# A change to a kernel

A Trainium2 kernel in raw Bass. Each change is traced through the code before it is run; then its result is given, and at the end why.

## The inputs

From the reference program:

~~~python
kernel_name = 'mk_vit_tower_cls_d1_tok_img1024_r4_d450f7'
~~~

The reference program's inputs, by name, type and shape:

~~~text
x: float32 [128, 3, 224, 224]
cls_tok: float32 [1, 1, 256]
L0_tok_W: float32 [256, 768]
L0_tok_b: float32 [256]
L0_attn_W_DQ: float32 [128, 16]
L0_attn_W_UQ: float32 [16, 128]
L0_attn_W_DKV: float32 [256, 16]
L0_attn_W_UKV: float32 [32, 256]
L0_attn_W_QR: float32 [64, 16]
L0_attn_W_KR: float32 [64, 16]
L0_attn_W_O: float32 [16, 16]
L0_attn_q_norm_w: float32 [16]
L0_attn_k_norm_w: float32 [16]
L0_ffn_cn_w1: float32 [256, 256]
L0_ffn_cn_b1: float32 [256]
L0_ffn_cn_w2: float32 [256, 128]
L0_ffn_cn_b2: float32 [128]
L0_ffn_cn_w3: float32 [128, 64]
L0_ffn_cn_b3: float32 [64]
L0_ffn_cn_w4: float32 [64, 1]
L0_ffn_cn_b4: float32 [1]
L0_ffn_gc_w1: float32 [256, 128]
L0_ffn_gc_b1: float32 [128]
L0_ffn_gc_w2: float32 [128, 64]
L0_ffn_gc_b2: float32 [64]
L0_ffn_gc_w3: float32 [64, 1]
L0_ffn_gc_b3: float32 [1]
L0_ffn_adaptive_range: float32 [1]
~~~

## The kernel

This version passes the check below. Parts that the changes do not touch are left out, as marked.

~~~python
from contextlib import ExitStack
import concourse.bass as bass
from concourse import mybir
F32 = mybir.dt.float32
BF16 = mybir.dt.bfloat16
F32R = mybir.dt.float32r
ALU = mybir.AluOpType
ACT = mybir.ActivationFunctionType
AX = mybir.AxisListType
P = 128
D = 256
FT = D // P
H = 16
HD = D // H
SLOT = 32
HG = H // 4
LN_EPS = 1e-5
RMS_EPS = 1.1920929e-07
NEG = -1e30
CYCLES = 3
# ... lines 21 to 26 left out
def build(nc, a, out):
    B, _, KT, NP = a["x"].shape
    T = NP + 1
    TS = [P, T - P]
    T1 = TS[1]
    TE = T + T % 2
# ... lines 33 to 36 left out
    G1, G2 = a["gc_w1"].shape[1], a["gc_w2"].shape[1]
    N2 = 2 * T
    h1_dram = nc.dram_tensor("h1_scratch", (B, T, D), F32, kind="Internal").ap()
    ctx = ExitStack()
    with ctx:
        def sb(name, shape, dt=F32):
            return ctx.enter_context(nc.sbuf_tensor(name, shape, dt))
        def sem(name):
            return ctx.enter_context(nc.semaphore(name))
        ps = ctx.enter_context(nc.psum_tensor("ps", [P, 8, 512], F32))
# ... lines 47 to 51 left out
        ident = sb("ident", [P, P])
# ... lines 53 to 57 left out
        power = sb("power", [P, 2 * H])
# ... lines 59 to 67 left out
        cn_w1 = sb("cn_w1", [P, FT, F1])
# ... lines 69 to 76 left out
        gc_w1 = sb("gc_w1", [P, FT, G1])
        gc_w2 = sb("gc_w2", [G1, G2])
        gc_w3 = sb("gc_w3", [G2, 1])
        gc_w3r = sb("gc_w3r", [G2, P])
        gc_b1 = sb("gc_b1", [G1, 1])
        gc_b2 = sb("gc_b2", [G2, 1])
        gc_b3 = sb("gc_b3", [P, 2])
        ar = sb("ar", [P, 1])
        sign = sb("sign", [P, 1])
        c_tf = sb("c_tf", [P, 1])
# ... lines 87 to 111 left out
        p0 = sb("p0", [P, 4, 4, T])
        p1 = sb("p1", [P, 4, 4, T1])
        ctxT = sb("ctxT", [P, HG, T])
        rden = sb("rden", [P, 2, H])
        att = sb("att", [P, 2, D])
        hl = sb("hl", [P, 2, 2, 2, D])
        hk = sb("hk", [P, 2, 2, 2, D])
        st2 = sb("st2", [P, 2, 4, 6])
        mv2 = sb("mv2", [P, 2, 4, 2])
# ... lines 121 to 127 stand in the diff
        gth = sb("gth", [P, 2, 2])
        alpha = sb("alpha", [P, 2, 2])
        a1 = sb("a1", [P, 2, F1 // P, N2])
        a2 = sb("a2", [F2, 2, N2])
        a3 = sb("a3", [F3, 2, N2])
        th = sb("th", [P, 2, N2])
        cs = sb("cs", [P, 2, N2])
        u0 = sb("u0", [P, 2, N2])
        u1 = sb("u1", [P, 2, N2])
        SA, SB, TT, TK, W = 0, (1, 2), (3, 4), 5, (6, 7)
# ... lines 138 to 143 left out
        s_cv = sem("dve_constants")
# ... lines 145 to 189 left out
        att_ready = sem("att_ready")
        h1_ready = sem("h1_ready")
        pool_waits = sem("pool_waits")
        dve_waits = sem("dve_waits")
        def two(name):
            return [sem(f"{name}_c{c}") for c in range(2)]
        hl_loaded, hk_loaded, out_stored = two("hl_loaded"), two("hk_loaded"), two("out_stored")
        bn2_done, mv2_ready, ve2_done, rstd2_done, hn2_ready = (
            two("bn2"), two("mv2"), two("ve2"), two("rstd2"), two("hn2"))
# ... lines 199 to 207 stand in the diff
            (tok_add[:, 0, :], a["tok_b"].partition_broadcast(P)),
            (tok_add[:, 1, :], a["tok_b"].partition_broadcast(P)),
            (wk_row[:], a["wk"].partition_broadcast(P)),
            (wq_row[:], a["wq"].partition_broadcast(P)),
            (wdq[:], a["wdq"]), (wuqT[:], a["wuqT"]), (wdkv[:], a["wdkv"]), (wukvT[:], a["wukvT"]),
            (wqr[:], a["wqr"]), (wkr[:], a["wkr"]), (woT[:], a["woT"]),
            (cn_w1[:], a["cn_w1"].rearrange("(t p) m -> p t m", p=P)),
# ... lines 215 to 219 left out
            (cn_b4[:, 0:1], a["cn_b4"].partition_broadcast(P)),
            (gc_w1[:], a["gc_w1"].rearrange("(t p) m -> p t m", p=P)),
            (gc_w2[:], a["gc_w2"]), (gc_w3[:], a["gc_w3"]),
            (gc_b1[:], a["gc_b1"].rearrange("(p o) -> p o", o=1)),
            (gc_b2[:], a["gc_b2"].rearrange("(p o) -> p o", o=1)),
# ... lines 225 to 231 stand in the diff
            step(1, 1, True, True)
            with eng.Fori(0, B // 2 - 1) as i:
                step(i * 2 + 2, 0, True, True)
                step(i * 2 + 3, 1, True, True)
            step(B, 0, False, True)
# ... lines 237 to 239 left out
        def _(sp):
            for dst, src in small_w:
                sp.dma_start(dst, src).then_inc(s_w, 16)
            sp.wait_ge(s_w, N_W - 16)
            sp.dma_start(tok_add[0:1, 0, :], a["cls"]).then_inc(s_w, 16)
            def load_x(m, par):
                sp.dma_start(xb[:, par, :, 1:T], a["x"][m]).then_inc(x_loaded[par], 16)
            def store_h1(m, par):
                sp.wait_ge(h1_ready, m * 2 + 1)
                sp.dma_start(h1_dram[m, 0:P, :], h1[:, par, 0, :]).then_inc(h1_stored[par], 16)
                sp.wait_ge(h1_ready, m * 2 + 2)
                sp.dma_start(h1_dram[m, P:T, :], h1[0:T1, par, 1, :]).then_inc(h1_stored[par], 16)
            load_x(0, 0)
            load_x(1, 1)
            sp.wait_ge(s_cv, 1)
            sp.wait_ge(s_pwc, 5)
            for n in range(8):
                sp.dma_start(w_qkv[HD * n:HD * n + HD, :, n, :], small[:, :, :]).then_inc(s_blk, 16)
            with sp.Fori(0, B // 2 - 1) as i:
                for par in range(2):
                    sp.wait_ge(tok_done, i * 4 + 2 * par + 2)
                    load_x(i * 2 + 2 + par, par)
                    store_h1(i * 2 + par, par)
            store_h1(B - 2, 0)
            store_h1(B - 1, 1)
            for par in range(2):
                sp.wait_ge(h1_stored[par], 16 * B)
            def load2(dst, i, c, s):
                for t in range(2):
                    src = h1_dram[:, t * P:t * P + TS[t], :].rearrange("(g n) p d -> g p n d", n=2)
                    sp.dma_start(dst[0:TS[t], c, t, :, :], src[i * 2 + c]).then_inc(s[c], 16)
            for c in range(2):
                load2(hl, 0, c, hl_loaded)
                load2(hk, 0, c, hk_loaded)
            def store_out(i, c):
                for t in range(2):
# ... lines 276 to 294 stand in the diff
            g.memset(ident[:], 0.0).then_inc(s_cp, 1)
            g.memset(mask0[:], 0.0).then_inc(s_cp, 1)
            g.memset(mask1[:], 0.0).then_inc(s_cp, 1)
            g.memset(sign[:], 1.0).then_inc(s_cp, 1)
            g.memset(power[:], -0.5).then_inc(s_cp, 1)
            g.memset(rms_eps[:], RMS_EPS).then_inc(s_cp, 1)
            pool.wait_ge(s_cp, 6)
            g.affine_select(out=ident[:], in_=ident[:], compare_op=ALU.not_equal, fill=1.0, base=0,
# ... lines 303 to 309 left out
            def wait(semaphore, value):
                pool.wait_ge(semaphore, value).then_inc(pool_waits, 1)
            def norm(m, t):
                M = TS[t]
                n = m * 2 + t + 1
                wait(mv_ready, n)
                g.tensor_scalar(ve[:M, t, :], mv[:M, t, 1:2], LN_EPS, None, ALU.add).then_inc(ve_done, 1)
                pool.wait_ge(ve_done, n)
                g.tensor_tensor(rstd[:M, t, :], ve[:M, t, :], power[:M, 0:1], ALU.pow).then_inc(rstd_done, 1)
            def k_sum(m, par, t):
# ... lines 320 to 324 left out
                g.tensor_tensor(k, k, wk, ALU.mult).then_inc(kw_done, 1)
                pool.wait_ge(kw_done, n)
                g.tensor_tensor(k, k, qkv[:M, par, t, R, :, 0:HD], ALU.add).then_inc(k_ready, 1)
            def low_parts(m, par, t):
# ... lines 329 to 331 left out
                g.tensor_tensor(q2[:M, t, :, 1, :], qkv[:M, par, t, Q, :, 0:HD], q2[:M, t, :, 0, :].bitcast(F32),
                                ALU.subtract).then_inc(q2_ready, 1)
                pool.wait_ge(k_high, n)
                g.tensor_tensor(k2[:M, t, :, 2, :], qkv[:M, par, t, K, :, 0:HD], k2[:M, t, :, 0, :].bitcast(F32),
                                ALU.subtract).then_inc(k2_ready, 1)
            def select(m, i):
                wait(e_done, m * 12 + 3 * i + 2)
# ... lines 339 to 341 left out
                wait(e_done, m * 12 + 3 * i + 3)
# ... lines 343 to 345 left out
            def residual(m, par):
                for t in range(2):
                    M = TS[t]
                    pool.wait_ge(att_ready, m * 2 + t + 1)
# ... lines 350 to 353 left out
            def step(n, par, new, old):
# ... lines 355 to 359 left out
                if new:
                    k_sum(n, par, 0)
                if old:
                    select(n - 1, 1)
                    select(n - 1, 2)
                if new:
                    low_parts(n, par, 0)
                if old:
                    select(n - 1, 3)
                if new:
                    k_sum(n, par, 1)
                    low_parts(n, par, 1)
                if old:
                    residual(n - 1, 1 - par)
# ... lines 374 to 408 stand in the diff
            def copy(o, i_):
                return s.activation(o, i_, ACT.Copy)
            def exps(m, i):
                for jj in range(2):
                    act.wait_ge(t_done, m * 12 + 3 * i + jj + 1)
                    s.activation(p0[:, i, 2 * jj:2 * jj + 2, :],
                                 ps[:, TT[jj], 0:2 * TE].rearrange("p (a b) -> p a b", b=TE)[:, :, 0:T],
# ... lines 416 to 419 left out
            def hnT_copy(m, t):
                act.wait_ge(hnT_done, m * 2 + t + 1)
                a, b = t * P, t * P + TS[t]
                copy(hnT[:, :, a:b], ps[:, W[1 - t], 0:N2].rearrange("p (f n) -> p f n", f=FT)[:, :, a:b])\
                    .then_inc(hnT_ready, 1)
            def qkv_copy(m, par, t, f):
# ... lines 426 to 429 left out
                copy(qkv[:M, par, t, :, 8 * f:8 * f + 8, 0:HD], bank).then_inc(qkv_ready, 1)
            def rms(m, t):
# ... lines 432 to 437 left out
                s.activation(rs[:M, t, :], ls[:M, t, :], ACT.Exp, scale=-0.5).then_inc(rs_ready, 1)
            def high_parts(m, par, t):
                M = TS[t]
                n = m * 2 + t + 1
                for src, dst, normed, high in ((Q, q2[:M, t, :, 0:3:2, :], qk_normed, q_high),
# ... lines 443 to 445 left out
                    copy(dst, x_.to_broadcast([M, H, 2, HD])).then_inc(high, 1)
# ... lines 447 to 455 left out
            def step(n, par, new, old):
# ... lines 457 to 476 left out
                if old:
                    exps(n - 1, 3)
                if new:
                    rms(n, 1)
                if old:
                    ctx1(n - 1)
                if new:
                    high_parts(n, par, 1)
            s.add_instruction(mybir.InstLoadActFuncSet(name=nc.get_next_instruction_name(), ins=[], outs=[],
                                                       engine=s.engine, act_func_set_id=LN_EXP_SET))
            act.wait_ge(s_cv, N_CV)
            act.wait_ge(s_cp, 10)
            images(act, step)
# ... lines 490 to 506 stand in the diff
                    for mt in range(2):
                        act.wait_ge(l_done[c], n + mt + 1)
                        s.activation(a1[:, c, mt, :], ps[:, 4 * c + mt, 0:N2], ACT.Gelu,
                                     bias=cn_b1[:, mt:mt + 1]).then_inc(l_ready[c], 1)
                elif l == 1:
                    act.wait_ge(l_done[c], n + 3)
                    s.activation(a2[:, c, :], ps[:, 4 * c + 2, 0:N2], ACT.Gelu, bias=cn_b2[:, 0:1])\
                     .then_inc(l_ready[c], 1)
                elif l == 2:
                    act.wait_ge(l_done[c], n + 4)
                    s.activation(a3[:, c, :], ps[:F3, 4 * c + 3, 0:N2], ACT.Gelu, bias=cn_b3[:, 0:1])\
                     .then_inc(l_ready[c], 1)
                else:
# ... lines 520 to 534 stand in the diff
            v.memset(w_qkv[:], 0.0).then_inc(s_cv, 1)
            v.memset(qkv[:], 0.0).then_inc(s_cv, 1)
            v.memset(xb[:, :, :, 0:1], 0.0).then_inc(s_cv, 1)
            v.memset(mxT[:].bitcast(F32), 0.0).then_inc(s_cv, 1)
            v.memset(q2[:].bitcast(F32), 0.0).then_inc(s_cv, 1)
            v.memset(k2[:].bitcast(F32), 0.0).then_inc(s_cv, 1)
            dve.wait_ge(s_cv, 2)
            v.memset(qkv[:, :, :, V, :, HD:HD + 1].rearrange("p a t h o -> p (a t) h o"), 1.0).then_inc(s_cv, 1)
            dve.wait_ge(s_w, N_W)
            v.tensor_scalar(wq_row[:], wq_row[:], float(HD) ** -0.5, None, ALU.mult).then_inc(s_cv, 1)
# ... lines 545 to 550 stand in the diff
            v.tensor_copy(gc_w3r[:], gc_w3[:, 0:1].to_broadcast([G2, P]))
            v.tensor_scalar(cn_b4[:, 1:2], cn_b4[:, 0:1], 0.5, None, ALU.mult)
            v.tensor_scalar(gc_b3[:, 1:2], gc_b3[:, 0:1], 0.5, None, ALU.mult)
            v.tensor_scalar(c_tf[:], sign[:], ar[:, 0:1], 0.3, ALU.mult, ALU.mult).then_inc(s_cv, 1)
            v.tensor_scalar(c_gf[:], sign[:], ar[:, 0:1], 0.7, ALU.mult, ALU.mult).then_inc(s_cv, 1)
            v.tensor_scalar(c_base[:], sign[:], 0.1, None, ALU.mult).then_inc(s_cv, 1)
# ... lines 557 to 560 left out
            v.tensor_tensor(small[:, R, :], ps[:HD, 3, 0:HD], wq_row[:HD, :], ALU.mult).then_inc(s_pwc, 1)
            dve.wait_ge(s_pw, 5)
            v.tensor_copy(small[:, V, :], ps[:HD, 4, 0:HD]).then_inc(s_pwc, 1)
            def embed(m, par, t):
                M = TS[t]
# ... lines 566 to 570 left out
            def stats(m, par, t):
# ... lines 572 to 574 left out
                v.bn_stats(st[:M, t, :], h[:M, par, t, :]).then_inc(bn_done, 1)
                dve.wait_ge(bn_done, n).then_inc(dve_waits, 1)
                v.bn_aggr(mv[:M, t, :], st[:M, t, :]).then_inc(mv_ready, 1)
            def hn_apply(m, par, t):
                M = TS[t]
                dve.wait_ge(rstd_done, m * 2 + t + 1)
                v.tensor_scalar(hn[:M, t, :], h[:M, par, t, :], mv[:M, t, 0:1], rstd[:M, t, :],
                                ALU.subtract, ALU.mult).then_inc(hn_ready, 1)
            def mxT_copy(m):
                dve.wait_ge(mx_transposed, m + 1)
                v.tensor_copy(mxT[:H, 0:T], ps[:H, TT[0], 0:T]).then_inc(mxT_ready, 1)
# ... lines 586 to 590 left out
            def rms_mul(m, par, t):
# ... lines 592 to 598 left out
                v.tensor_tensor(y2[:M, t, :], y, y, ALU.mult).then_inc(y2_ready, 1)
                dve.wait_ge(xh_ready, n)
                dve.wait_ge(y2_ready, n)
                v.tensor_tensor(y2[:M, t, :], y2[:M, t, :], xh[:M, t, :], ALU.mult).then_inc(y2x_ready, 1)
# ... lines 603 to 608 left out
                v.tensor_tensor(qk, qk, r, ALU.mult).then_inc(qk_normed, 1)
# ... lines 610 to 618 left out
            def attend(m):
                for t in range(2):
# ... lines 621 to 628 left out
                    v.tensor_tensor(att[:M, t, :].rearrange("p (h d) -> p h d", d=HD), c[:, :, 0:HD], r,
                                    ALU.mult).then_inc(att_ready, 1)
            def maxima(m, i):
                n = m * 12 + 3 * i
                dve.wait_ge(s_done, n + 1)
                v.tensor_reduce(mx[:, 0, head(i, 0)[2]:head(i, 3)[2] + 1:2], ps[:, SA, :].rearrange("p (a b) -> p a b", b=P),
                                AX.X, ALU.max, negate=True).then_inc(s_max, 1)
                for jj in range(2):
                    dve.wait_ge(s_done, n + 2 + jj)
                    v.tensor_reduce(mx[:T1, 1, head(i, 2 * jj)[2]:head(i, 2 * jj + 1)[2] + 1:2],
                                    ps[:T1, SB[jj], 0:2 * TE].rearrange("p (a b) -> p a b", b=TE),
                                    AX.X, ALU.max, negate=True).then_inc(s_max, 1)
            def step(n, par, new, old):
# ... lines 642 to 653 left out
                if new:
                    embed(n, par, 1)
                    stats(n, par, 1)
                if old:
                    maxima(n - 1, 3)
                    mxT_copy(n - 1)
                if new:
                    hn_apply(n, par, 1)
                    for t in range(2):
                        rms_sum(n, t)
                        rms_mul(n, par, t)
                if old:
                    ctx0(n - 1)
# ... lines 667 to 722 stand in the diff
            pe.wait_ge(s_w, N_W)
            t_.matmul(ps[:HD, 0, 0:HD], wdq[:], wuqT[:], start=True, stop=True).then_inc(s_pw, 1)
            for c in range(2):
                mm = t_.matmul(ps[:HD, 1, 0:HD], wdkv[:, c, :], wukvT[:, c, 0:HD], start=c == 0, stop=c == 1)
            mm.then_inc(s_pw, 1)
            for c in range(2):
                mm = t_.matmul(ps[:HD, 2, 0:HD], wukvT[:, c, HD:2 * HD], wdkv[:, c, :], start=c == 0, stop=c == 1)
            mm.then_inc(s_pw, 1)
            t_.matmul(ps[:HD, 3, 0:HD], wkr[:], wqr[:], start=True, stop=True).then_inc(s_pw, 1)
            pe.wait_ge(s_pwc, 3)
            t_.matmul(ps[:HD, 4, 0:HD], a_v[:], woT[:], start=True, stop=True).then_inc(s_pw, 1)
            pe.wait_ge(s_cv, N_CV)
            pe.wait_ge(s_pwc, 5)
            pe.wait_ge(s_cp, 10)
            def tok(m, par, t, ks=None):
                M = TS[t]
                for k in range(KT) if ks is None else ks:
                    mm = t_.matmul(ps[:M, W[0], 0:D], xb[:, par, k, t * P:t * P + M], w_tok[:, k, :],
                                   start=k == 0, stop=k == KT - 1)
                if ks is None or KT - 1 in ks:
                    mm.then_inc(tok_done, 1)
            def mx_transpose(m):
                for t in range(2):
                    M = TS[t]
                    mm = t_.transpose(ps[:H, TT[0], t * P:t * P + M], mx[:M, t, :], ident[:M, :M])
                mm.then_inc(mx_transposed, 1)
            def hn_transpose(m, t):
                M = TS[t]
                pe.wait_ge(hn_ready, m * 2 + t + 1)
                for f in range(FT):
                    mm = t_.transpose(ps[:, W[1 - t], f * T + t * P:f * T + t * P + M],
                                      hn[:M, t, f * P:f * P + P], ident[:M, :M])
                mm.then_inc(hnT_done, 1)
# ... lines 756 to 759 left out
            def scoresT(m, i):
                n = m * 12 + 3 * i
                again = i > 0 or later(m, 1)
                def bank(b, ks, width, keys, queries):
# ... lines 764 to 768 left out
                    for x_, k in enumerate(ks):
                        rows, j, h = head(i, k)
                        mm = t_.matmul(ps[:M, b, x_ * width:x_ * width + width],
                                       ident_r[:, h:h + 1].to_broadcast([P, M]), mxT[:, queries],
                                       start=False, stop=k == ks[-1])
                    mm.then_inc(t_done, 1)
# ... lines 775 to 781 left out
            def pv(m, par, jj):
                pe.wait_ge(m_done, m * 8 + 4 * jj + 4)
                for j2 in range(2):
# ... lines 785 to 789 left out
                    for i in range(4):
                        mm = t_.matmul(ps[SLOT * i:SLOT * i + SLOT, W[1 - jj], j2 * T + P:j2 * T + T],
                                       qkv[:T1, par, 1, V, 4 * j + i, :], p1[:T1, j // 2 * 2 + i % 2, (4 * j + i) % 8 // 2, :], start=False, stop=True,
                                       tile_position=(0, SLOT * i))
                mm.then_inc(pv_done, 1)
            def qk_transpose(x2, banks, b):
                for j2 in range(2):
                    h = 2 * (2 * b + j2)
                    for t in range(2):
                        M = TS[t]
                        ME = (P, E1)[t]
                        mm = t_.matmul(ps[:, banks[b], j2 * TE + t * P:j2 * TE + t * P + ME],
                                       x2[:M, t, h:h + 2, :, :].rearrange("p h s d -> p (h s d)"),
                                       ident_r[:M, :ME], start=True, stop=True)
                mm.then_inc(qk_transposed, 1)
            def ctx_transpose(m, t):
                M = TS[t]
                for j in range(4):
                    mm = t_.transpose(ps[:M, TT[t], j * P:j * P + P], ctxT[:, j, t * P:t * P + M], ident[:, :])
                mm.then_inc(ctx_transposed, 1)
# ... lines 810 to 828 left out
            def step(n, par, new, old):
# ... lines 830 to 835 left out
                if old:
                    if later(o, 1):
                        pe.wait_ge(att_ready, o * 2)
# ... lines 839 to 884 left out
                if new:
                    project(n, 1, 1)
                if old:
                    if new:
# ... lines 889 to 891 left out
                    if new:
                        pe.wait_ge(qkv_ready, n * 4 + 4)
                    pv(o, opar, 1)
                    pe.wait_ge(ctx0_ready, o + 1)
                    pe.wait_ge(ctx1_ready, o + 1)
                    ctx_transpose(o, 0)
# ... lines 898 to 978 stand in the diff
    from concourse.bass_utils import run_bass_kernel_spmd
    def lay(name, prefix="L0_"):
        return np.asarray(inputs[prefix + name])
    x = np.asarray(inputs["x"])
    B, C, Hh, Ww = x.shape
    S = 16
    gh, gw = Hh // S, Ww // S
    KT = C * S * S // P
    patches = x.reshape(B, C, gh, S, gw, S).transpose(0, 1, 3, 5, 2, 4).reshape(B, KT, P, gh * gw)
    w = lay("tok_W")
    arrays = {
        "x": patches.transpose(0, 2, 1, 3),
        "cls": np.asarray(inputs["cls_tok"]).reshape(1, D),
        "w_tok": w.T.reshape(KT, P, D).transpose(1, 0, 2),
# ... lines 993 to 1014 left out
~~~

## The check

Each version is built for the chip and then run in the instruction-level simulator with its race detector on. The run must end, and the outputs must be finite and agree with the reference within bounds. A version can fail by a data race, a semaphore race, a deadlock, NaN or inf, wrong values, a read of memory that it has not written, or a refusal by the build. The simulator fills memory that was never written with NaN and refuses most reads of bytes that still belong to an earlier tile.

## Change 1, to the kernel above

~~~diff
--- before.py
+++ after.py
@@ -121,7 +121,7 @@
         ve2 = sb("ve2", [P, 2, 4])
         rstd2 = sb("rstd2", [P, 2, 4])
         hn2 = sb("hn2", [P, 2, 4, D])
-        X = sb("X", [P, 2, FT, N2])
+        X = sb("X", [P, 2, 3, FT, N2])
         gsum = sb("gsum", [P, 2, FT, 2])
         ga1 = sb("ga1", [G1, 2, 2])
         ga2 = sb("ga2", [G2, 2, 2])
@@ -199,9 +199,21 @@
         x_done, x_ready, gsum_ready = two("x_transposed"), two("x_ready"), two("gsum_ready")
         g_done, g_ready, alpha_ready = two("g_done"), two("g_ready"), two("alpha_ready")
         l_done, l_ready = two("layer_done"), two("layer_ready")
-        cs_ready, u_ready = two("cs_ready"), two("u_ready")
-        u1_ready, xd_ready, xp_ready = two("u1_ready"), two("x_dve"), two("x_pool")
+        cs_ready, u0_ready, u1_ready = two("cs_ready"), two("u0_ready"), two("u1_ready")
+        x0_new, x1_new = two("x0_new"), two("x1_new")
         y_done, y_ready = two("y_transposed"), two("y_ready")
+        PAIRS = B // 4
+        def pairs(eng, body):
+            if PAIRS == 1:
+                body(0, False, False)
+            else:
+                body(0, False, True)
+                if PAIRS > 2:
+                    with eng.Fori(1, PAIRS - 1) as i:
+                        body(i, True, True)
+                body(PAIRS - 1, True, False)
+        def state(cyc):
+            return 2 - cyc % 2 if cyc else 0
         block = ctx.enter_context(nc.Block())
         small_w = [
             (w_tok[:], a["w_tok"]),
@@ -225,7 +237,7 @@
             (gc_b3[:, 0:1], a["gc_b3"].partition_broadcast(P)),
             (ar[:], a["ar"].partition_broadcast(P)),
         ]
-        N_CV = 14
+        N_CV = 15
         N_W = 16 * (len(small_w) + 1)
         def images(eng, step):
             step(0, 0, True, False)
@@ -276,19 +288,26 @@
                     sp.wait_ge(y_ready[c], i * 2 + t + 1)
                     dst = out[:, t * P:t * P + TS[t], :].rearrange("(g n) p d -> g p n d", n=2)
                     sp.dma_start(dst[i * 2 + c], hk[0:TS[t], c, t, :, :]).then_inc(out_stored[c], 16)
-            if B > 4:
-                with sp.Fori(0, B // 4 - 1) as i:
-                    for c in range(2):
-                        sp.wait_ge(hn2_ready[c], i * 4 + 4)
-                        load2(hl, i + 1, c, hl_loaded)
-                    for c in range(2):
-                        store_out(i, c)
-                        sp.wait_ge(out_stored[c], i * 32 + 32)
-                        load2(hk, i + 1, c, hk_loaded)
+            def next_hl(i):
+                for c in range(2):
+                    sp.wait_ge(hn2_ready[c], i * 4)
+                    load2(hl, i, c, hl_loaded)
+            def store_and_next_hk(i):
+                for c in range(2):
+                    store_out(i, c)
+                    sp.wait_ge(out_stored[c], i * 32 + 32)
+                    load2(hk, i + 1, c, hk_loaded)
+            if PAIRS > 1:
+                next_hl(1)
+                if PAIRS > 2:
+                    with sp.Fori(0, PAIRS - 2) as i:
+                        next_hl(i + 2)
+                        store_and_next_hk(i)
+                store_and_next_hk(PAIRS - 2)
             for c in range(2):
-                store_out(B // 4 - 1, c)
+                store_out(PAIRS - 1, c)
             for c in range(2):
-                sp.wait_ge(out_stored[c], 32 * (B // 4))
+                sp.wait_ge(out_stored[c], 32 * PAIRS)
         @block.gpsimd
         def _(pool):
             g = nc.gpsimd
@@ -374,35 +393,13 @@
             pool.wait_ge(s_w, N_W)
             images(pool, step)
             def norm2(i, c):
-                for t in range(2):
-                    M = TS[t]
-                    wait(mv2_ready[c], i * 4 + 2 * t + 2)
-                    g.tensor_scalar(ve2[:M, c, 2 * t:2 * t + 2], mv2[:M, c, 2 * t:2 * t + 2, 1], LN_EPS, None,
-                                    ALU.add).then_inc(ve2_done[c], 1)
-                    pool.wait_ge(ve2_done[c], i * 2 + t + 1)
-                    g.tensor_tensor(rstd2[:M, c, 2 * t:2 * t + 2], ve2[:M, c, 2 * t:2 * t + 2],
-                                    power[:M, 0:2], ALU.pow).then_inc(rstd2_done[c], 1)
-                    wait(rstd2_done[c], i * 2 + t + 1)
-                    for n in range(2):
-                        k = 2 * t + n
-                        g.tensor_scalar(hn2[:M, c, k, :], hl[:M, c, t, n, :], mv2[:M, c, k, 0:1],
-                                        rstd2[:M, c, k:k + 1], ALU.subtract, ALU.mult)\
-                         .then_inc(hn2_ready[c], 1)
-            def update_x1(i, c, cyc):
-                n = i * CYCLES + cyc + 1
-                pool.wait_ge(cs_ready[c], n)
-                pool.wait_ge(u_ready[c], n)
-                pool.wait_ge(u1_ready[c], n)
-                g.tensor_tensor(X[:, c, 1, :], X[:, c, 1, :], u1[:, c, :], ALU.subtract)\
-                 .then_inc(xp_ready[c], 1)
-            def pass2(i):
+                wait(mv2_ready[c], i * 4 + 4)
+                g.tensor_scalar(ve2[:, c, :], mv2[:, c, :, 1], LN_EPS, None, ALU.add).then_inc(ve2_done[c], 1)
+                pool.wait_ge(ve2_done[c], i + 1)
+                g.tensor_tensor(rstd2[:, c, :], ve2[:, c, :], power[:, 0:4], ALU.pow).then_inc(rstd2_done[c], 1)
+            with pool.Fori(0, PAIRS) as i:
                 for c in range(2):
                     norm2(i, c)
-                for cyc in range(CYCLES):
-                    for c in range(2):
-                        update_x1(i, c, cyc)
-            with pool.Fori(0, B // 4) as i:
-                pass2(i)
         @block.scalar
         def _(act):
             s = nc.scalar
@@ -490,17 +487,18 @@
             def x_copy(i, c):
                 for f in range(FT):
                     act.wait_ge(x_done[c], i * 2 + f + 1)
-                    copy(X[:, c, f, :], ps[:, 4 * c + f, 0:N2]).then_inc(x_ready[c], 1)
-            def gnet(i, c):
-                act.wait_ge(g_done[c], i * 3 + 1)
-                s.activation(ga1[:, c, :], ps[:G1, 4 * c + 3, 0:2], ACT.Gelu, bias=gc_b1[:, 0:1],
-                             scale=1.0 / T).then_inc(g_ready[c], 1)
-                act.wait_ge(g_done[c], i * 3 + 2)
-                s.activation(ga2[:, c, :], ps[:G2, 4 * c + 3, 0:2], ACT.Gelu, bias=gc_b2[:, 0:1])\
-                 .then_inc(g_ready[c], 1)
-                act.wait_ge(g_done[c], i * 3 + 3)
-                s.activation(gth[:, c, :], ps[:, 4 * c + 3, 0:2], ACT.Tanh, bias=gc_b3[:, 1:2], scale=0.5)\
-                 .then_inc(g_ready[c], 1)
+                    copy(X[:, c, 0, f, :], ps[:, 4 * c + f, 0:N2]).then_inc(x_ready[c], 1)
+            def gnet(i, c, l):
+                act.wait_ge(g_done[c], i * 3 + l + 1)
+                if l == 0:
+                    s.activation(ga1[:, c, :], ps[:G1, 4 * c + 3, 0:2], ACT.Gelu, bias=gc_b1[:, 0:1],
+                                 scale=1.0 / T).then_inc(g_ready[c], 1)
+                elif l == 1:
+                    s.activation(ga2[:, c, :], ps[:G2, 4 * c + 3, 0:2], ACT.Gelu, bias=gc_b2[:, 0:1])\
+                     .then_inc(g_ready[c], 1)
+                else:
+                    s.activation(gth[:, c, :], ps[:, 4 * c + 3, 0:2], ACT.Tanh, bias=gc_b3[:, 1:2], scale=0.5)\
+                     .then_inc(g_ready[c], 1)
             def layer(i, c, cyc, l):
                 n = (i * CYCLES + cyc) * 5
                 if l == 0:
@@ -520,15 +518,41 @@
                     act.wait_ge(l_done[c], n + 5)
                     s.activation(th[:, c, :], ps[:, 4 * c + 2, 0:N2], ACT.Tanh, bias=cn_b4[:, 1:2], scale=0.5)\
                      .then_inc(l_ready[c], 1)
-            with act.Fori(0, B // 4) as i:
+            def pass2(i, prev, nxt):
+                for cyc in range(CYCLES):
+                    last = nxt and cyc == CYCLES - 1
+                    layer(i, 0, cyc, 0)
+                    if last:
+                        gnet(i + 1, 0, 0)
+                    if cyc or prev:
+                        layer(i if cyc else i - 1, 1, (cyc - 1) % CYCLES, 2)
+                    layer(i, 0, cyc, 1)
+                    if cyc or prev:
+                        layer(i if cyc else i - 1, 1, (cyc - 1) % CYCLES, 3)
+                    layer(i, 0, cyc, 2)
+                    layer(i, 0, cyc, 3)
+                    if nxt and cyc == 1:
+                        x_copy(i + 1, 0)
+                    if last:
+                        gnet(i + 1, 0, 1)
+                        gnet(i + 1, 1, 0)
+                    layer(i, 1, cyc, 0)
+                    if last:
+                        gnet(i + 1, 1, 1)
+                    layer(i, 1, cyc, 1)
+                    if nxt and cyc == 1:
+                        x_copy(i + 1, 1)
+                    if last:
+                        gnet(i + 1, 0, 2)
+                        gnet(i + 1, 1, 2)
+            for c in range(2):
+                x_copy(0, c)
+            for l in range(3):
                 for c in range(2):
-                    x_copy(i, c)
-                for c in range(2):
-                    gnet(i, c)
-                for cyc in range(CYCLES):
-                    for l in range(4):
-                        for c in range(2):
-                            layer(i, c, cyc, l)
+                    gnet(0, c, l)
+            pairs(act, pass2)
+            layer(PAIRS - 1, 1, CYCLES - 1, 2)
+            layer(PAIRS - 1, 1, CYCLES - 1, 3)
         @block.vector
         def _(dve):
             v = nc.vector
@@ -545,6 +569,7 @@
             dve.wait_ge(s_cv, 8)
             v.tensor_tensor(wk_row[:], wk_row[:], wq_row[:], ALU.mult).then_inc(s_cv, 1)
             dve.wait_ge(s_cp, 10)
+            v.memset(mv2[:], 1.0).then_inc(s_cv, 1)
             v.tensor_copy(ident_b[:], ident[:]).then_inc(s_cv, 1)
             v.tensor_copy(ident_r[:], ident[:]).then_inc(s_cv, 1)
             v.tensor_copy(cn_w4r[:], cn_w4[:, 0:1].to_broadcast([F3, P]))
@@ -667,56 +692,93 @@
                     attend(n - 1)
             images(dve, step)
             def stats2(i, c):
-                for t in range(2):
+                dve.wait_ge(hl_loaded[c], i * 32 + 32)
+                for k in range(4):
+                    t, n = divmod(k, 2)
+                    v.bn_stats(st2[:TS[t], c, k, :], hl[:TS[t], c, t, n, :]).then_inc(bn2_done[c], 1)
+                dve.wait_ge(bn2_done[c], i * 4 + 4).then_inc(dve_waits, 1)
+                for k in range(4):
+                    M = TS[k // 2]
+                    v.bn_aggr(mv2[:M, c, k, :], st2[:M, c, k, :]).then_inc(mv2_ready[c], 1)
+            def apply2(i, c, first):
+                dve.wait_ge(rstd2_done[c], i + 1)
+                if not first:
+                    dve.wait_ge(x_done[c], i * 2)
+                for k in range(4):
+                    t, n = divmod(k, 2)
                     M = TS[t]
-                    dve.wait_ge(hl_loaded[c], i * 32 + 32)
-                    for n in range(2):
-                        k = 2 * t + n
-                        v.bn_stats(st2[:M, c, k, :], hl[:M, c, t, n, :]).then_inc(bn2_done[c], 1)
-                        dve.wait_ge(bn2_done[c], i * 4 + k + 1).then_inc(dve_waits, 1)
-                        v.bn_aggr(mv2[:M, c, k, :], st2[:M, c, k, :]).then_inc(mv2_ready[c], 1)
+                    v.tensor_scalar(hn2[:M, c, k, :], hl[:M, c, t, n, :], mv2[:M, c, k, 0:1],
+                                    rstd2[:M, c, k:k + 1], ALU.subtract, ALU.mult).then_inc(hn2_ready[c], 1)
             def gsums(i, c):
                 dve.wait_ge(x_ready[c], i * 2 + 2)
-                v.tensor_reduce(gsum[:, c, :, :], X[:, c, :, :].rearrange("p f (n t) -> p (f n) t", t=T), AX.X,
+                v.tensor_reduce(gsum[:, c, :, :], X[:, c, 0, :, :].rearrange("p f (n t) -> p (f n) t", t=T), AX.X,
                                 ALU.add).then_inc(gsum_ready[c], 1)
             def alphas(i, c):
                 dve.wait_ge(g_ready[c], i * 3 + 3)
                 v.tensor_scalar(alpha[:, c, :], gth[:, c, :], c_gf[:, 0:1], c_base[:, 0:1], ALU.mult, ALU.add)\
                  .then_inc(alpha_ready[c], 1)
-            def update(i, c, cyc):
+            def update(i, c, cyc, first):
                 n = i * CYCLES + cyc + 1
+                old, new = X[:, c, state(cyc)], X[:, c, state(cyc + 1)]
                 dve.wait_ge(alpha_ready[c], i + 1)
                 dve.wait_ge(l_ready[c], n * 5)
-                v.tensor_scalar(cs[:, c, 0:T], th[:, c, 0:T], c_tf[:, 0:1], alpha[:, c, 0:1],
-                                ALU.mult, ALU.add)
-                v.tensor_scalar(cs[:, c, T:N2], th[:, c, T:N2], c_tf[:, 0:1], alpha[:, c, 1:2],
-                                ALU.mult, ALU.add).then_inc(cs_ready[c], 1)
-                dve.wait_ge(cs_ready[c], n)
-                v.tensor_tensor(u0[:, c, :], X[:, c, 1, :], cs[:, c, :], ALU.mult).then_inc(u_ready[c], 1)
-                v.tensor_tensor(u1[:, c, :], X[:, c, 0, :], cs[:, c, :], ALU.mult).then_inc(u1_ready[c], 1)
-                dve.wait_ge(u_ready[c], n)
+                for im in range(2):
+                    v.tensor_scalar(cs[:, c, im * T:im * T + T], th[:, c, im * T:im * T + T], c_tf[:, 0:1],
+                                    alpha[:, c, im:im + 1], ALU.mult, ALU.add).then_inc(cs_ready[c], 1)
+                dve.wait_ge(cs_ready[c], n * 2)
+                v.tensor_tensor(u0[:, c, :], old[:, 1, :], cs[:, c, :], ALU.mult).then_inc(u0_ready[c], 1)
+                v.tensor_tensor(u1[:, c, :], old[:, 0, :], cs[:, c, :], ALU.mult).then_inc(u1_ready[c], 1)
+                if cyc == 0 and not first:
+                    dve.wait_ge(y_done[c], i * 2)
+                dve.wait_ge(u0_ready[c], n)
+                v.tensor_tensor(new[:, 0, :], old[:, 0, :], u0[:, c, :], ALU.add).then_inc(x0_new[c], 1)
                 dve.wait_ge(u1_ready[c], n)
-                v.tensor_tensor(X[:, c, 0, :], X[:, c, 0, :], u0[:, c, :], ALU.add).then_inc(xd_ready[c], 1)
+                v.tensor_tensor(new[:, 1, :], old[:, 1, :], u1[:, c, :], ALU.subtract).then_inc(x1_new[c], 1)
             def finish(i, c):
                 dve.wait_ge(hk_loaded[c], i * 32 + 32)
                 for t in range(2):
                     M = TS[t]
                     dve.wait_ge(y_done[c], i * 2 + t + 1)
                     y = hk[:M, c, t, :, :]
-                    v.tensor_tensor(y, y, ps[:M, 4 * c + t, :].rearrange("p (n d) -> p n d", n=2), ALU.add)\
+                    v.tensor_tensor(y, y, ps[:M, 4 * c + 2 + t, :].rearrange("p (n d) -> p n d", n=2), ALU.add)\
                      .then_inc(y_ready[c], 1)
-            with dve.Fori(0, B // 4) as i:
-                for c in range(2):
-                    stats2(i, c)
-                for c in range(2):
-                    gsums(i, c)
-                for c in range(2):
-                    alphas(i, c)
-                for cyc in range(CYCLES):
-                    for c in range(2):
-                        update(i, c, cyc)
-                for c in range(2):
-                    finish(i, c)
+            def pass2(i, prev, nxt):
+                if prev:
+                    finish(i - 1, 0)
+                    update(i - 1, 1, CYCLES - 1, False)
+                    alphas(i, 1)
+                if nxt:
+                    stats2(i + 1, 0)
+                update(i, 0, 0, not prev)
+                if prev:
+                    finish(i - 1, 1)
+                if nxt:
+                    apply2(i + 1, 0, False)
+                    stats2(i + 1, 1)
+                update(i, 1, 0, not prev)
+                if nxt:
+                    apply2(i + 1, 1, False)
+                update(i, 0, 1, False)
+                if nxt:
+                    gsums(i + 1, 0)
+                update(i, 1, 1, False)
+                if nxt:
+                    gsums(i + 1, 1)
+                update(i, 0, 2, False)
+                if nxt:
+                    alphas(i + 1, 0)
+            for c in range(2):
+                stats2(0, c)
+            for c in range(2):
+                apply2(0, c, True)
+            for c in range(2):
+                gsums(0, c)
+            for c in range(2):
+                alphas(0, c)
+            pairs(dve, pass2)
+            finish(PAIRS - 1, 0)
+            update(PAIRS - 1, 1, CYCLES - 1, False)
+            finish(PAIRS - 1, 1)
         @block.tensor
         def _(pe):
             t_ = nc.tensor
@@ -898,81 +960,112 @@
                     ctx_transpose(o, 1)
             images(pe, step)
             def x_transpose(i, c):
+                pe.wait_ge(hn2_ready[c], i * 4 + 4)
                 for f in range(FT):
-                    for t in range(2):
+                    for k in range(4):
+                        t, n = divmod(k, 2)
                         M = TS[t]
-                        if f == 0:
-                            pe.wait_ge(hn2_ready[c], i * 4 + 2 * t + 2)
-                        for n in range(2):
-                            mm = t_.transpose(ps[:, 4 * c + f, n * T + t * P:n * T + t * P + M],
-                                              hn2[:M, c, 2 * t + n, f * P:f * P + P], ident[:M, :M])
+                        mm = t_.transpose(ps[:, 4 * c + f, n * T + t * P:n * T + t * P + M],
+                                          hn2[:M, c, k, f * P:f * P + P], ident[:M, :M])
                     mm.then_inc(x_done[c], 1)
-            def gnet(i, c):
+            def gnet(i, c, l):
                 b = 4 * c + 3
-                pe.wait_ge(gsum_ready[c], i + 1)
-                for f in range(FT):
-                    mm = t_.matmul(ps[:G1, b, 0:2], gc_w1[:, f, :], gsum[:, c, f, :], start=f == 0, stop=f == FT - 1)
+                if l == 0:
+                    pe.wait_ge(gsum_ready[c], i + 1)
+                    for f in range(FT):
+                        mm = t_.matmul(ps[:G1, b, 0:2], gc_w1[:, f, :], gsum[:, c, f, :], start=f == 0,
+                                       stop=f == FT - 1)
+                else:
+                    pe.wait_ge(g_ready[c], i * 3 + l)
+                    mm = t_.matmul(ps[:G2, b, 0:2], gc_w2[:], ga1[:, c, :], start=True, stop=True) if l == 1 else \
+                        t_.matmul(ps[:, b, 0:2], gc_w3r[:], ga2[:, c, :], start=True, stop=True)
                 mm.then_inc(g_done[c], 1)
-                pe.wait_ge(g_ready[c], i * 3 + 1)
-                t_.matmul(ps[:G2, b, 0:2], gc_w2[:], ga1[:, c, :], start=True, stop=True).then_inc(g_done[c], 1)
-                pe.wait_ge(g_ready[c], i * 3 + 2)
-                t_.matmul(ps[:, b, 0:2], gc_w3r[:], ga2[:, c, :], start=True, stop=True).then_inc(g_done[c], 1)
-            def layer(i, c, cyc, l):
+            def layer(i, c, cyc, l, prev=True, nxt=True):
                 n = (i * CYCLES + cyc) * 5
+                last = cyc == CYCLES - 1
                 if l == 0:
-                    for mt in range(2):
+                    if last and nxt:
+                        pe.wait_ge(x_ready[c], i * 2 + 4)
+                    for f in range(FT):
                         if cyc:
-                            pe.wait_ge(xd_ready[c], i * CYCLES + cyc)
-                            pe.wait_ge(xp_ready[c], i * CYCLES + cyc)
-                        else:
+                            pe.wait_ge((x0_new, x1_new)[f][c], i * CYCLES + cyc)
+                        elif f == 0:
                             pe.wait_ge(x_ready[c], i * 2 + 2)
-                        for f in range(FT):
-                            mm = t_.matmul(ps[:, 4 * c + mt, 0:N2], cn_w1[:, f, mt * P:mt * P + P], X[:, c, f, :],
-                                           start=f == 0, stop=f == FT - 1)
-                        mm.then_inc(l_done[c], 1)
+                        for mt in range(2):
+                            mm = t_.matmul(ps[:, 4 * c + mt, 0:N2], cn_w1[:, f, mt * P:mt * P + P],
+                                           X[:, c, state(cyc), f, :], start=f == 0, stop=f == FT - 1)
+                            if f == FT - 1:
+                                mm.then_inc(l_done[c], 1)
                 elif l == 1:
+                    if cyc == 0 and prev:
+                        pe.wait_ge(y_ready[c], i * 2)
                     for f in range(2):
                         pe.wait_ge(l_ready[c], n + f + 1)
                         mm = t_.matmul(ps[:, 4 * c + 2, 0:N2], cn_w2[:, f, :], a1[:, c, f, :], start=f == 0, stop=f == 1)
                     mm.then_inc(l_done[c], 1)
                 elif l == 2:
                     pe.wait_ge(l_ready[c], n + 3)
-                    if cyc == 0:
-                        pe.wait_ge(g_ready[c], i * 3 + 3)
+                    pe.wait_ge(g_ready[c], i * 3 + 6 if last and nxt and c else i * 3 + 4 if last and nxt else i * 3 + 3)
                     t_.matmul(ps[:F3, 4 * c + 3, 0:N2], cn_w3[:], a2[:, c, :], start=True, stop=True)\
                       .then_inc(l_done[c], 1)
                 else:
                     pe.wait_ge(l_ready[c], n + 4)
                     t_.matmul(ps[:, 4 * c + 2, 0:N2], cn_w4r[:], a3[:, c, :], start=True, stop=True)\
                       .then_inc(l_done[c], 1)
-            def y_transpose(i, c):
-                pe.wait_ge(xd_ready[c], i * CYCLES + CYCLES)
-                pe.wait_ge(xp_ready[c], i * CYCLES + CYCLES)
+            def y_transpose(i, c, nxt):
+                pe.wait_ge(x0_new[c], i * CYCLES + CYCLES)
+                pe.wait_ge(x1_new[c], i * CYCLES + CYCLES)
+                if nxt:
+                    pe.wait_ge(g_ready[c], i * 3 + 6)
                 for t in range(2):
                     M = TS[t]
                     for n in range(2):
                         for f in range(FT):
-                            mm = t_.transpose(ps[:M, 4 * c + t, n * D + f * P:n * D + f * P + P],
-                                              X[:, c, f, n * T + t * P:n * T + t * P + M], ident[:, :])
+                            mm = t_.transpose(ps[:M, 4 * c + 2 + t, n * D + f * P:n * D + f * P + P],
+                                              X[:, c, state(CYCLES), f, n * T + t * P:n * T + t * P + M], ident[:, :])
                     mm.then_inc(y_done[c], 1)
-            def pass2(i, first):
+            def pass2(i, prev, nxt):
+                for cyc in range(CYCLES):
+                    last = nxt and cyc == CYCLES - 1
+                    layer(i, 0, cyc, 0, prev, nxt)
+                    if last:
+                        gnet(i + 1, 0, 0)
+                    if cyc == 0 and prev:
+                        y_transpose(i - 1, 0, True)
+                    if cyc or prev:
+                        layer(i if cyc else i - 1, 1, (cyc - 1) % CYCLES, 2)
+                    layer(i, 0, cyc, 1, prev)
+                    if cyc or prev:
+                        layer(i if cyc else i - 1, 1, (cyc - 1) % CYCLES, 3)
+                    layer(i, 0, cyc, 2, prev, nxt)
+                    layer(i, 0, cyc, 3)
+                    if nxt and cyc == 1:
+                        x_transpose(i + 1, 0)
+                    if last:
+                        gnet(i + 1, 0, 1)
+                        gnet(i + 1, 1, 0)
+                    layer(i, 1, cyc, 0, prev, nxt)
+                    if last:
+                        gnet(i + 1, 1, 1)
+                    if cyc == 0 and prev:
+                        y_transpose(i - 1, 1, True)
+                    layer(i, 1, cyc, 1, prev)
+                    if nxt and cyc == 1:
+                        x_transpose(i + 1, 1)
+                    if last:
+                        gnet(i + 1, 0, 2)
+                        gnet(i + 1, 1, 2)
+            pe.wait_ge(att_ready, 2 * B)
+            for c in range(2):
+                x_transpose(0, c)
+            for l in range(3):
                 for c in range(2):
-                    if not first:
-                        pe.wait_ge(y_ready[c], i * 2)
-                    x_transpose(i, c)
-                for c in range(2):
-                    gnet(i, c)
-                for cyc in range(CYCLES):
-                    for l in range(4):
-                        for c in range(2):
-                            layer(i, c, cyc, l)
-                for c in range(2):
-                    y_transpose(i, c)
-            pe.wait_ge(att_ready, 2 * B)
-            pass2(0, True)
-            if B > 4:
-                with pe.Fori(1, B // 4) as i:
-                    pass2(i, False)
+                    gnet(0, c, l)
+            pairs(pe, pass2)
+            y_transpose(PAIRS - 1, 0, False)
+            layer(PAIRS - 1, 1, CYCLES - 1, 2, nxt=False)
+            layer(PAIRS - 1, 1, CYCLES - 1, 3)
+            y_transpose(PAIRS - 1, 1, False)
 def kernel(**inputs):
     import numpy as np
     import concourse.bacc as bacc
~~~

### Trace

**1. Hunks in order.**
- `X` becomes `[P, 2, 3, FT, N2]`, three states per chain.
- Semaphores: `xd_ready`, `xp_ready` and `u_ready` go; `u0_ready`, `x0_new`, `x1_new` come. `pairs` and `state` are new.
- `N_CV` 14 to 15, with `v.memset(mv2[:], 1.0)`.
- SP: `next_hl` and `store_and_next_hk`.
- Pool: `norm2` loses the normalisation; `update_x1` is removed.
- ACT: per-layer `gnet`; chain 1 staggered behind chain 0; x_copy to state 0.
- DVE: split stats, `apply2`, both X updates; `finish` reads banks 4c+2+t.
- PE: the same stagger, y in banks 4c+2 and 4c+3, next pair's x transposes and gnet inside pair i.

**2. Constants.** `s_cv` increments: six memsets, the ones column (7), `wq_row` (8), `wk_row` (9), mv2 (10), `ident_b` and `ident_r` (12), `c_tf`, `c_gf`, `c_base` (15). This equals `N_CV`. The literal waits 2 and 8 come before the new memset, so their meaning stands.

**3. Pool reads.** `ve2[:, c, :]` reads all 128 partitions of `mv2[:, c, :, 1]`, while `bn_aggr` writes only T1 for t=1. Are the tail rows unwritten? The memset supplies 1.0 there, and pow of 1.00001 is finite. `power[:, 0:4]` lies inside 2*H = 32 columns, all set to -0.5. Pool waits `mv2_ready[c]` at 4i+4, four increments per pair. All operands are SBUF, legal for Pool.

**4. Statistics reuse.** `apply2(i)` waits `rstd2_done[c]` at i+1; Pool's pow follows its wait on all four `bn_aggr`, so mv2 as a scalar pointer is covered by a semaphore round trip. The Trainium skill says a same-engine read after write on DVE needs one. Pool overwrites rstd2 for i+1 only after `mv2_ready` 4i+8, raised behind `apply2(i)` on DVE's strict FIFO.

**5. hn2 and hl.** `apply2(i+1, c, False)` waits `x_done[c]` at 2i+2, which is x_transpose(i) complete. `next_hl(1)` waits `hn2_ready` at 4, pair 0 applied; for pair 2 it waits 8. Each load adds 32, matching i*32+32. hl cannot be overwritten under `apply2`.

**6. SP order, could it block?** It runs hl1; then hl2, store 0, hk1; hl3, store 1, hk2; finally store PAIRS-2. hl(i+2) needs `apply2(i+1)`, in DVE body i. Store i needs `finish(i)`, in body i+1. `stats2(i+2)` in body i+1 needs hl(i+2), behind store i-1, whose finish lies in body i. No cycle appears. With PAIRS 2 the loop is skipped, with hl1 and hk1 still loaded.

**7. X states.** `state` gives 0, 1, 2, 1 for 0 to 3. Update 0 writes state 1, which y_transpose(i-1) reads; `dve.wait_ge(y_done[c], i * 2)` closes that. Update 1 writes state 2, last read in pair i-1. Update 2 writes state 1, read by cycle 1's layer 0, whose results are upstream of its `l_ready`.

Does x_copy(i+1) overwrite state 0 while update(i, c, 0) reads it? x_transpose(i+1, c) follows layer(i, c, 1, 0) on PE, which waited `x0_new` and `x1_new` at 3i+1. Those are raised by the adds that read the old state, and ACT then waits `x_done`.

**8. Update on DVE.** `cs_ready` gains two per update and the wait is n*2. Adds wait `u0_ready` n and `u1_ready` n. cs, u0 and u1 are per chain. The removed Pool waits on `cs_ready`, `u_ready` and `u1_ready` belonged only to `update_x1`. PE now waits x0_new before f=0 and x1_new before f=1, the halves each writes.

**9. Layer 0 accumulation.** The loop is now f outer, mt inner, so two groups are open at once. They sit in banks 4c and 4c+1. `first_mm` clears only its own bank, so neither disturbs the other. `l_done` rises at f=1 for mt 0, then mt 1, as ACT expects.

**10. Banks 4c and 4c+1.** x_transpose(i+1, 0) follows layer(i, 0, 1, 1), which waited for both a1 reads; for chain 1 the same holds at the end of cycle 1. Layer 0 of cycle 2 waits `x_ready` at 2i+4, both x_copies. Cycle 0 of pair i+1 follows layer 1 of cycle 2, with its a1 waits.

**11. Bank 4c+3 in cycle 2.** Chain 0: gnet l0 follows layer 3 of cycle 1, which waited for a3. Layer 2 then waits `g_ready` 3i+4, so ACT has read gnet l0. gnet l1 follows layer 3 (a3 read), and l2 waits 3i+5. y_transpose waits 3i+6. Chain 1: l0, l1 and l2 all precede layer(i, 1, 2, 2), which the c branch makes wait 3i+6. For the final pair `nxt=False` gives 3i+3, which is reachable.

**12. Banks 4c+2 and y.** y_transpose(i, c) waits both x_new at 3i+3; update came after the tanh read of bank 4c+2. The next layer 1 waits `y_ready[c]` at 2(i+1), both finish adds, before banks 4c+2 and later 4c+3 are written.

**13. Cyclic waits, body i+1.** PE: layer 0 chain 0, y(i,0), layer(i,1,2,2), layer(i+1,0,0,1) needing finish(i,0), then layer(i,1,2,3). DVE: finish(i,0) first, then update(i,1,2), `alphas(i+1,1)`, stats, update(i+1,0,0), finish(i,1). update(i,1,2) needs layer(i,1,2,3), which needs only finish(i,0). finish(i,1) needs y(i,1), behind layer(i+1,1,0,0) with x_ready already met. layer(i+1,1,0,1) waits that finish, which precedes `apply2`. ACT lists layers in PE's order.

In cycle 2, gsums(i+1,0) stands before update(i,1,1) and gsums(i+1,1) after it; their consumers come in that order on PE.

**14. Ends.** Body 0 omits pair -1 work. After `pairs`, PE runs y(0), layers 2 and 3, y(1); DVE finish(0), update, finish(1); ACT layers 2 and 3. Counts match: the last `y_done` is 2*PAIRS and `out_stored` 32*PAIRS.

**15. gth, alpha, gsum.** alpha[c] is rewritten after update(·, c, 2) on DVE. gth and gsum rewrites follow `alphas(i, c)` through `gsum_ready` and `g_ready`.

**16. Space.** X adds 32*N2 bytes per partition, at most 16 KiB with N2 within a bank. Many allocations are left out, so no total can be formed.

**17. Weighing.** No printed line leaves an opening. The riskiest access is bank 4c+3, shared by gnet, layer 2 and y; the `g_ready` thresholds 3i+4 and 3i+6 close it. The residue is SBUF space and unprinted lines. The forecast is a pass.

Verdict before the run: it passes the check (chance of passing: 82 in 100).

### Result

The version passed the check.

## Why change 1 passed

A near version read memory that it had not written, or went out of bounds:

~~~text
RuntimeError: Attempt to read data for sbuf tensor mv2 (id: 79) accessed memory that's partially uninitialized
~~~

From that version to this one:

~~~diff
--- before.py
+++ after.py
@@ -238,5 +238,5 @@
             (ar[:], a["ar"].partition_broadcast(P)),
         ]
-        N_CV = 14
+        N_CV = 15
         N_W = 16 * (len(small_w) + 1)
         def images(eng, step):
@@ -570,4 +570,5 @@
             v.tensor_tensor(wk_row[:], wk_row[:], wq_row[:], ALU.mult).then_inc(s_cv, 1)
             dve.wait_ge(s_cp, 10)
+            v.memset(mv2[:], 1.0).then_inc(s_cv, 1)
             v.tensor_copy(ident_b[:], ident[:]).then_inc(s_cv, 1)
             v.tensor_copy(ident_r[:], ident[:]).then_inc(s_cv, 1)
@@ -746,4 +747,5 @@
                     finish(i - 1, 0)
                     update(i - 1, 1, CYCLES - 1, False)
+                    alphas(i, 1)
                 if nxt:
                     stats2(i + 1, 0)
@@ -766,5 +768,4 @@
                 if nxt:
                     alphas(i + 1, 0)
-                    alphas(i + 1, 1)
             for c in range(2):
                 stats2(0, c)
~~~

Norm work now runs once over all four statistics slots: `g.tensor_scalar(ve2[:, c, :], mv2[:, c, :, 1], ...)` reads 128 partitions. For k = 2 and 3, `v.bn_aggr(mv2[:M, c, k, :], ...)` writes only `TS[1]` of them, so without another writer the rows above that stay unwritten.

`v.memset(mv2[:], 1.0).then_inc(s_cv, 1)` writes every row, ahead of the aggregates on the Vector queue. The Trainium skill gives that queue as strict FIFO, and Pool waits `mv2_ready[c]` at i*4 + 4. `N_CV = 15` counts the added increment. The spare rows become finite and `apply2` never reads them, since it slices `[:M`.

The near version lacks the memset, and its message names `mv2` as partially uninitialized. It names no instruction; of the printed reads of `mv2`, only Pool's goes past the rows that `bn_aggr` writes. The rule, no read of unwritten bytes, comes from the check and the message.

The same diff moves `alphas(i, 1)` behind `update(i - 1, 1, CYCLES - 1, False)`. With it at the end of the previous body, `alpha[:, 1, :]` would be overwritten before that last update read it. The message does not concern this; its own effect was not run.

On a chip. No chip run of this version is shown, and a pass in the simulator leaves that open.

The trace in hindsight. The forecast was right. Step 3 decided it: it set the full-height read of `mv2` against the shorter `bn_aggr` writes and closed it with the memset. Step 2's recount of `s_cv` to 15 holds. Step 15 also names the `alpha` order that separates the near version. Step 16 left the space total open because allocations are left out; the passing build settles that it fits. Step 17 called bank 4c+3 the riskiest access, whereas the near version failed at `mv2`; the thresholds 3i+4 and 3i+6 do recount correctly.

To carry over. When per-slice operations on unequal partition counts are merged into one full-height operation, check who writes the extra partitions before the first read, and recount the semaphore total if a memset is added for them.
